# A change to a kernel

A Trainium2 kernel in Tile for eight cores. Each change is traced through the code before it is run; then its result is given, and at the end why.

## The inputs

From the reference program:

~~~python
kernel_name = 'mk_seq_preln_d1_jaxref_r4_332231'
_drawn_inputs = setup_float32
def setup_float32(seed: int=0):
    np.random.seed(seed)
    _w = jnp.asarray
    def _L0_attn_setup():
        import jax, jax.numpy as jnp
        import numpy as np
        B, S, QD = (2, 1024, 512)
        H, D = (32, 64)
        INNER = H * D
        key = jax.random.key(0)
        ks = jax.random.split(key, 6)
        scale = 1.0 / np.sqrt(QD)
        return {'hidden_states': jax.random.normal(ks[0], (B, S, QD), dtype=jnp.float32), 'Wq': jax.random.normal(ks[1], (QD, INNER), dtype=jnp.float32) * scale, 'Wk': jax.random.normal(ks[2], (QD, INNER), dtype=jnp.float32) * scale, 'Wv': jax.random.normal(ks[3], (QD, INNER), dtype=jnp.float32) * scale, 'Wo': jax.random.normal(ks[4], (INNER, QD), dtype=jnp.float32) * (1.0 / np.sqrt(INNER)), 'bo': jax.random.normal(ks[5], (QD,), dtype=jnp.float32) * 0.01}
    _L0_attn_in = _L0_attn_setup()
    def _L0_ffn_setup():
        import jax, jax.numpy as jnp
        import numpy as np
        E, TOP_K, D, H = (8, 2, 512, 352)
        B, S = (2, 512)
        key = jax.random.key(0)
        ks = jax.random.split(key, 8)
        x = jax.random.normal(ks[0], (B, S, D), dtype=jnp.float32)
        gate_w = jax.random.normal(ks[1], (E, D), dtype=jnp.float32) * (1.0 / np.sqrt(D))
        gate_b = jax.random.normal(ks[2], (E,), dtype=jnp.float32) * 0.01
        bias = jnp.zeros((E,), dtype=jnp.float32)
        w1 = jax.random.normal(ks[3], (E, H, D), dtype=jnp.float32) * (1.0 / np.sqrt(D))
        b1 = jax.random.normal(ks[4], (E, H), dtype=jnp.float32) * 0.01
        w2 = jax.random.normal(ks[5], (E, D, H), dtype=jnp.float32) * (1.0 / np.sqrt(H))
        b2 = jax.random.normal(ks[6], (E, D), dtype=jnp.float32) * 0.01
        return {'x': x, 'gate_w': gate_w, 'gate_b': gate_b, 'bias': bias, 'w1': w1, 'b1': b1, 'w2': w2, 'b2': b2}
    _L0_ffn_in = _L0_ffn_setup()
    _d = {'L0_attn_hidden_states': _L0_attn_in['hidden_states'], 'L0_attn_Wq': _L0_attn_in['Wq'], 'L0_attn_Wk': _L0_attn_in['Wk'], 'L0_attn_Wv': _L0_attn_in['Wv'], 'L0_attn_Wo': _L0_attn_in['Wo'], 'L0_attn_bo': _L0_attn_in['bo'], 'L0_ffn_gate_w': _L0_ffn_in['gate_w'], 'L0_ffn_gate_b': _L0_ffn_in['gate_b'], 'L0_ffn_bias': _L0_ffn_in['bias'], 'L0_ffn_w1': _L0_ffn_in['w1'], 'L0_ffn_b1': _L0_ffn_in['b1'], 'L0_ffn_w2': _L0_ffn_in['w2'], 'L0_ffn_b2': _L0_ffn_in['b2']}
    _x0 = _d['L0_attn_hidden_states']
    _d['L0_attn_hidden_states'] = jax.random.normal(jax.random.fold_in(jax.random.key(0), 1), (1, 2048, 512), dtype=_x0.dtype)
    del _x0
    return _d
def setup_float32(seed=0):
    import zlib
    import numpy as np
    out = dict(_drawn_inputs(seed))
    spreads = {'L0_ffn_bias': (0.0, 0.1)}
    factors = {'L0_ffn_b1': 8.0, 'L0_ffn_b2': 8.0}
    for name, (base, spread) in spreads.items():
        noise = np.random.default_rng([zlib.crc32(name.encode()), seed]).standard_normal(out[name].shape)
        drawn = base * np.exp(spread * noise) if base else spread * noise
        out[name] = jnp.asarray(drawn.astype(out[name].dtype))
    for name, factor in factors.items():
        out[name] = (out[name] * factor).astype(out[name].dtype)
    return out
def setup_inputs():
    return {k: jnp.asarray(v).astype(jnp.bfloat16) for k, v in setup_float32(0).items()}
~~~

## The kernel

This version passes the check below.

~~~python
from contextlib import ExitStack
from concourse import bass, mybir
F32 = mybir.dt.float32
BF16 = mybir.dt.bfloat16
U32 = mybir.dt.uint32
ALU = mybir.AluOpType
ACT = mybir.ActivationFunctionType
ENG = mybir.EngineType
CORES = ("core_a", "core_b", "hbm")
G = 2816
NT = 22
def input_shard_spec():
    return {
        "L0_attn_hidden_states": (None, CORES, None),
        "L0_ffn_w1": (None, None, CORES),
        "L0_ffn_w2": (None, CORES, None),
    }
def kernel(tc, ins, outs):
    nc = tc.nc
    x_d = ins["L0_attn_hidden_states"]
    out_d = outs[0]
    def after(later, earlier, why):
        tc.add_manual_dep(later.ins, earlier.ins.name,
                          mybir.DependencyInfo(mybir.DependencyClass.Sync, mybir.DependencyReason.DATA), reason=why)
    with ExitStack() as ctx:
        const = ctx.enter_context(tc.tile_pool(name="const", bufs=1))
        big = ctx.enter_context(tc.tile_pool(name="big", bufs=1))
        work = ctx.enter_context(tc.tile_pool(name="work", bufs=2))
        PS = bass.MemoryType.PSUM
        mm = ctx.enter_context(tc.tile_pool(name="mm", bufs=2, space=PS))
        nmp = ctx.enter_context(tc.tile_pool(name="nmp", bufs=2, space=PS))
        tpp = ctx.enter_context(tc.tile_pool(name="tpp", bufs=2, space=PS))
        ph1 = tc.alloc_tile_pool(name="ph1", bufs=1)
        kvr = big.tile([128, 1040], BF16, name="kvr")
        kvg = big.tile([128, 16, 65], BF16, name="kvg")
        w1a = big.tile([128, 4, G], BF16, name="w1a")
        w2a = big.tile([128, 8, NT, 64], BF16, name="w2a")
        og0 = big.tile([128, 8, 512], BF16, name="og0")
        PIECES = ((0, 4), (4, 6), (6, 8))
        og1 = [big.tile([128, 8, 64 * (b - a)], BF16, name=f"og1{a}") for a, b in PIECES]
        nc.scalar.preload_act_table_set("silu_and_others")
        xs = [const.tile([128, 512], BF16, name=f"xs{t}") for t in range(2)]
        for t in range(2):
            nc.sync.dma_start(out=xs[t][:], in_=x_d[0, t * 128:(t + 1) * 128, :])
        w = {}
        def load_w(nm, key, c, pool):
            tl = pool.tile([128, 4, 512], BF16, name=f"{nm}{c}")
            w[nm, c] = tl
            return nc.sync.dma_start(
                out=tl[:], in_=ins[key][:, c * 512:(c + 1) * 512].rearrange("(k p) n -> p k n", p=128))
        w1s = big.tile([128, NT, 64], BF16, name="w1s")
        w2s = big.tile([64, 8, 352], BF16, name="w2s")
        load_w("wk", "L0_attn_Wk", 0, ph1)
        load_w("wv", "L0_attn_Wv", 0, ph1)
        nc.sync.dma_start(out=w2s[:], in_=ins["L0_ffn_w2"].rearrange("e d h -> d e h"))
        last = None
        gw = const.tile([8, 512], BF16, name="gw")
        b1r = const.tile([NT, 128], BF16, name="b1r")
        b2s = const.tile([8, 512], BF16, name="b2s")
        bob = const.tile([128, 512], BF16, name="bob")
        gb2 = const.tile([128, 2, 8], BF16, name="gb2")
        for c in range(1, 4):
            load_w("wk", "L0_attn_Wk", c, ph1)
            if c == 2:
                nc.sync.dma_start(
                    out=w1s[:],
                    in_=ins["L0_ffn_w1"].rearrange("e h d -> (e h) d").rearrange("(t p) d -> p t d", p=128))
            load_w("wv", "L0_attn_Wv", c, ph1)
            if c == 3:
                nc.sync.dma_start(out=gw[:], in_=ins["L0_ffn_gate_w"][:, :])
                nc.sync.dma_start(out=b1r[:], in_=ins["L0_ffn_b1"][:, :].flatten().rearrange("(t p) -> t p", p=128))
                nc.sync.dma_start(out=bob[:], in_=ins["L0_attn_bo"][None, :].to_broadcast([128, 512]))
                nc.sync.dma_start(out=b2s[:], in_=ins["L0_ffn_b2"][:, :])
                nc.sync.dma_start(out=gb2[:, 0, :], in_=ins["L0_ffn_gate_b"][None, :].to_broadcast([128, 8]))
                nc.sync.dma_start(out=gb2[:, 1, :], in_=ins["L0_ffn_bias"][None, :].to_broadcast([128, 8]))
        for c in range(4):
            last = load_w("wq", "L0_attn_Wq", c, big)
        ident = const.tile([128, 128], BF16, name="ident")
        nc.gpsimd.memset(ident[:], 1.0)
        nc.gpsimd.affine_select(out=ident[:], in_=ident[:], pattern=[[1, 128]], base=0, channel_multiplier=-1,
                                compare_op=ALU.is_equal, fill=0.0)
        neghalf = const.tile([128, 1], F32, name="neghalf")
        nc.gpsimd.memset(neghalf[:], -0.5)
        half = const.tile([128, 1], F32, name="half")
        nc.gpsimd.memset(half[:], 0.5)
        warm = const.tile([128, 512], BF16, name="warm")
        nc.vector.memset(warm[:], 0.0)
        def ln_stats(src):
            st = work.tile([128, 6], F32, name="st")
            mv = work.tile([128, 2], F32, name="mv")
            rs = work.tile([128, 2], F32, name="rs")
            nc.vector.bn_stats(out=st[:], in_=src)
            nc.vector.bn_aggr(out=mv[:], in_=st[:])
            nc.vector.tensor_scalar_add(rs[:, 1:2], mv[:, 1:2], 1e-5)
            nc.gpsimd.tensor_tensor(rs[:, 0:1], rs[:, 1:2], neghalf[:], ALU.pow)
            return mv, rs
        xnT = big.tile([128, 4, 256], BF16, name="xnT")
        xn = []
        rs1 = [const.tile([128, 1], F32, name=f"rs1{t}") for t in range(2)]
        clamp = [const.tile([128, 1], F32, name=f"clamp{t}") for t in range(2)]
        for t in range(2):
            st = work.tile([128, 6], F32, name="st")
            mv = work.tile([128, 2], F32, name="mv")
            nc.vector.bn_stats(out=st[:], in_=xs[t][:])
            nc.vector.bn_aggr(out=mv[:], in_=st[:])
            xn.append(work.tile([128, 512], BF16, name="xn"))
            nc.vector.tensor_scalar_sub(xn[t][:], xs[t][:], mv[:, 0:1])
            v = work.tile([128, 1], F32, name="v")
            nc.vector.tensor_scalar_add(v[:], mv[:, 1:2], 1e-5)
            nc.gpsimd.tensor_tensor(rs1[t][:], v[:], neghalf[:], ALU.pow)
            nc.gpsimd.tensor_tensor(clamp[t][:], v[:], half[:], ALU.pow)
            nc.gpsimd.tensor_scalar_mul(clamp[t][:], clamp[t][:], 1e-6)
        K = [ph1.tile([128, 2048], BF16, name=f"K{t}") for t in range(2)]
        V = [ph1.tile([128, 16, 130], BF16, name=f"V{t}") for t in range(2)]
        for t in range(2):
            nc.gpsimd.memset(V[t][:].rearrange("p a (h e) -> p (a h) e", h=2)[:, :, 64:65], 1.0)
        sched = tc.manual_schedule(engines={ENG.PE})
        ctx.enter_context(sched)
        cc = ctx.enter_context(tc.collective(
            replica_groups=[list(range(8))],
            shared_outs=[kvr[:], kvg[:], w1a[:], w2a[:], og0[:], *[o[:] for o in og1]], sems=8))
        s_a2a, s_ag, s_w1, s_w2, s_o0, *s_o1 = cc.sems
        ps = mm.tile([128, 512], F32, name="ps")
        for i in range(8):
            nc.tensor.matmul(ps[:], lhsT=warm[:, 0:128], rhs=warm[:], start=True, stop=True)
        for t in range(2):
            tp = tpp.tile([128, 4, 128], BF16, name="tp")
            for k in range(4):
                nc.tensor.transpose(tp[:, k, :], xn[t][:, k * 128:(k + 1) * 128], ident[:])
            nc.scalar.copy(out=xnT[:, :, t * 128:(t + 1) * 128], in_=tp[:])
        pay = big.tile([128, 16, 65], BF16, name="pay")
        def proj_k(c):
            for t in range(2):
                ps = mm.tile([128, 512], F32, name="ps")
                for k in range(4):
                    nc.tensor.matmul(ps[:], lhsT=xnT[:, k, t * 128:(t + 1) * 128], rhs=w["wk", c][:, k, :],
                                     start=k == 0, stop=k == 3)
                nc.scalar.activation(out=K[t][:, c * 512:(c + 1) * 512], in_=ps[:], func=ACT.Relu,
                                     scale=rs1[t][:, 0:1])
        def proj_v(c):
            for t in range(2):
                ps = mm.tile([128, 512], F32, name="ps")
                for k in range(4):
                    nc.tensor.matmul(ps[:], lhsT=xnT[:, k, t * 128:(t + 1) * 128], rhs=w["wv", c][:, k, :],
                                     start=k == 0, stop=k == 3)
                nc.vector.tensor_scalar_mul(
                    V[t][:].rearrange("p a (h e) -> p (a h) e", h=2)[:, 8 * c:8 * c + 8, 0:64],
                    ps[:].rearrange("p (a e) -> p a e", a=8), rs1[t][:, 0:1])
        def kvpairs(c):
            ps = nmp.tile([128, 2, 512], F32, name="nm")
            for i in range(4):
                p = 4 * c + i
                for t in range(2):
                    for h in range(2):
                        nc.tensor.matmul(ps[64 * h:64 * h + 64, 0, 65 * i:65 * i + 65],
                                         lhsT=K[t][:, p * 128 + 64 * h:p * 128 + 64 * h + 64],
                                         rhs=V[t][:, p, 65 * h:65 * h + 65], start=t == 0, stop=t == 1,
                                         tile_position=(0, 64 * h))
            nc.vector.tensor_copy(out=pay[:, 4 * c:4 * c + 4, :],
                                  in_=ps[:, 0, 0:260].rearrange("p (a e) -> p a e", a=4))
        w2t = big.tile([128, NT, 64], BF16, name="w2t")
        w2sf = w2s[:].rearrange("p e h -> p (e h)")
        w1t = big.tile([64, G], BF16, name="w1t")
        def w2_tr(b):
            tp = tpp.tile([128, 11, 64], BF16, name="tp")
            for t in range(11):
                g = b * 11 + t
                nc.tensor.transpose(tp[:, t, :], w2sf[:, g * 128:(g + 1) * 128], ident[0:64, 0:64])
            nc.scalar.copy(out=w2t[:, b * 11:b * 11 + 11, :], in_=tp[:])
        def w1_tr(b):
            lo, hi = b * 8, min(NT, b * 8 + 8)
            tp = tpp.tile([128, 8, 128], BF16, name="tp")
            for t in range(lo, hi):
                nc.tensor.transpose(tp[0:64, t - lo, :], w1s[:, t, :], ident[:])
            nc.scalar.copy(out=w1t[:, lo * 128:hi * 128], in_=tp[0:64, 0:hi - lo, :].rearrange("p a b -> p (a b)"))
        proj_k(0)
        proj_v(0)
        proj_k(1)
        w2_tr(0)
        proj_v(1)
        kvpairs(0)
        w2_tr(1)
        proj_k(2)
        proj_v(2)
        kvpairs(1)
        proj_k(3)
        w1_tr(0)
        proj_v(3)
        w1_tr(1)
        kvpairs(2)
        w1_tr(2)
        n1 = 0
        def send_w1(k, dep):
            n = cc.remote_dma_broadcast_einops(w1a[:, k, :], w1t[16 * k:16 * k + 16, :], remote_sem=s_w1,
                                               repeat="R p c -> S (R p) c")
            after(cc.last_trigger, dep, "behind the loads")
            return n
        n1 += send_w1(0, last)
        selsum = const.tile([128, 16], BF16, name="selsum")
        sel32 = const.tile([128, 16], F32, name="sel32")
        nc.vector.reduce_sum(out=sel32[:], in_=ident[:].rearrange("a (r p) -> a p r", p=16), axis=mybir.AxisListType.X)
        nc.vector.tensor_copy(out=selsum[:], in_=sel32[:])
        selE = const.tile([8, 8, 128], BF16, name="selE")
        nc.gpsimd.memset(selE[:], 1.0)
        nc.gpsimd.affine_select(out=selE[:], in_=selE[:], pattern=[[1, 8], [0, 128]], base=0, channel_multiplier=-1,
                                compare_op=ALU.is_equal, fill=0.0)
        iota8 = const.tile([128, 8], F32, name="iota8")
        nc.gpsimd.iota(iota8[:], pattern=[[1, 8]], base=0, channel_multiplier=0, allow_small_or_imprecise_dtypes=True)
        xb = [const.tile([128, 512], F32, name=f"xb{t}") for t in range(2)]
        for t in range(2):
            nc.gpsimd.tensor_add(xb[t][:], xs[t][:], bob[:])
        gb = const.tile([128, 8], F32, name="gb")
        nc.gpsimd.tensor_add(gb[:], gb2[:, 0, :], gb2[:, 1, :])
        gwp = const.tile([8, 4, 8, 16], BF16, name="gwp")
        nc.gpsimd.tensor_copy(out=gwp[:], in_=gw[:].rearrange("e (r k q) -> e k r q", r=8, k=4))
        gwT = const.tile([128, 4, 8], BF16, name="gwT")
        b1T = const.tile([128, NT], F32, name="b1T")
        tp = tpp.tile([128, 4 * 8 + NT], BF16, name="tp")
        for k in range(4):
            nc.tensor.transpose(tp[:, 8 * k:8 * k + 8], gwp[:, k, :, :].rearrange("e r q -> e (r q)"), ident[0:8, 0:8])
        nc.tensor.transpose(tp[:, 32:32 + NT], b1r[:], ident[0:NT, 0:NT])
        nc.vector.tensor_copy(out=gwT[:].rearrange("p a b -> p (a b)"), in_=tp[:, 0:32])
        nc.vector.tensor_copy(out=b1T[:], in_=tp[:, 32:32 + NT])
        qT = big.tile([128, 16, 256], BF16, name="qT")
        def qproj(j):
            ps = mm.tile([128, 2, 256], F32, name="ps")
            for i in range(2):
                p = 2 * j + i
                for k in range(4):
                    nc.tensor.matmul(ps[:, i, :], lhsT=w["wq", p // 4][:, k, (p % 4) * 128:(p % 4 + 1) * 128],
                                     rhs=xnT[:, k, :], start=k == 0, stop=k == 3)
            nc.scalar.activation(out=qT[:, 2 * j:2 * j + 2, :], in_=ps[:], func=ACT.Relu)
        qproj(0)
        kvpairs(3)
        ph1.release()
        ph2 = ctx.enter_context(tc.tile_pool(name="ph2", bufs=1, reuse_waits="tile"))
        n = cc.remote_dma_broadcast_einops(kvr[:], pay[:].rearrange("p a e -> p (a e)"), remote_sem=s_a2a,
                                           rearrange="R (S p) c -> S (R p) c")
        x1 = cc.last_trigger
        cc.wait_inc(s_a2a, n, acquire=[kvr[:]])
        wo = []
        for c in range(4):
            wo.append(big.tile([128, 4, 512], BF16, name=f"wo{c}"))
        def load_wo(c, dep):
            d = nc.sync.dma_start(
                out=wo[c][:],
                in_=ins["L0_attn_Wo"][c * 512:(c + 1) * 512, :].rearrange("(k p) n -> p k n", p=128))
            after(d, dep, "behind the exchange")
            return d
        load_wo(0, x1)
        for j in range(1, 4):
            qproj(j)
        kv16 = big.tile([16, 1040], BF16, name="kv16")
        ps = nmp.tile([128, 2, 512], F32, name="nm")
        ps2 = mm.tile([128, 512], F32, name="ps")
        for i, (lo, n) in enumerate(((0, 512), (512, 512), (1024, 16))):
            o = ps[0:16, i, 0:n] if i < 2 else ps2[0:16, 0:n]
            nc.tensor.matmul(o, lhsT=selsum[:], rhs=kvr[:, lo:lo + n], start=True, stop=True)
        nc.vector.tensor_copy(out=kv16[:, 0:1024], in_=ps[0:16, :, :].rearrange("p a b -> p (a b)"))
        nc.vector.tensor_copy(out=kv16[:, 1024:1040], in_=ps2[0:16, 0:16])
        n = cc.remote_dma_broadcast_einops(kvg[:].rearrange("p a e -> p (a e)"), kv16[:], remote_sem=s_ag,
                                           repeat="R p c -> S (R p) c")
        x2t = cc.last_trigger
        cc.wait_inc(s_ag, n, acquire=[kvg[:]])
        for c in range(1, 4):
            d = load_wo(c, x2t)
        for k in range(1, 4):
            n1 += send_w1(k, d)
        cc.wait_inc(s_w1, n1, acquire=[w1a[:]])
        n2 = cc.remote_dma_broadcast_einops(
            w2a[:].rearrange("p r a b -> p r (a b)"), w2t[:].rearrange("p a b -> p (a b)"), remote_sem=s_w2,
            repeat="R p c -> S p R c")
        cc.wait_inc(s_w2, n2, acquire=[w2a[:]])
        qproj(4)
        qproj(5)
        aT = [ph2.tile([128, 16, 128], BF16, name=f"aT{t}") for t in range(2)]
        aN = [ph2.tile([128, 16, 2, 64], BF16, name=f"aN{t}") for t in range(2)]
        def attn(t, p0, n):
            ps = nmp.tile([128, 2, 512], F32, name="nm")
            for i in range(n):
                for h in range(2):
                    nc.tensor.matmul(ps[:, h, 65 * i:65 * i + 65],
                                     lhsT=qT[64 * h:64 * h + 64, p0 + i, t * 128:(t + 1) * 128],
                                     rhs=kvg[64 * h:64 * h + 64, p0 + i, :], start=True, stop=True,
                                     tile_position=(64 * h, 0))
            pv = ps[:, :, 0:65 * n].rearrange("p h (a e) -> p h a e", e=65)
            rc = work.tile([128, 2, 6], F32, name="rc")
            nc.vector.tensor_scalar_max(rc[:, :, 0:n], pv[:, :, :, 64], clamp[t][:, 0:1])
            nc.vector.reciprocal(rc[:, :, 0:n], rc[:, :, 0:n])
            nc.vector.tensor_mul(aN[t][:, p0:p0 + n, :, :].rearrange("p a h e -> p h a e"), pv[:, :, :, 0:64],
                                 rc[:, :, 0:n].unsqueeze(3).to_broadcast([128, 2, n, 64]))
        def attn_tr(t, b):
            tp = tpp.tile([128, 8, 128], BF16, name="tp")
            for i in range(8):
                nc.tensor.transpose(tp[:, i, :], aN[t][:, b * 8 + i, :, :].rearrange("p h e -> p (h e)"), ident[:])
            nc.scalar.copy(out=aT[t][:, b * 8:b * 8 + 8, :], in_=tp[:])
        x2 = [ph2.tile([128, 512], F32, name=f"x2{t}") for t in range(2)]
        xT = [ph2.tile([128, 4, 128], BF16, name=f"xT{t}") for t in range(2)]
        xTl = [ph2.tile([128, 4, 128], BF16, name=f"xTl{t}") for t in range(2)]
        cT = [ph2.tile([8, 128], BF16, name=f"cT{t}") for t in range(2)]
        cb = [ph2.tile([128, 8, 128], BF16, name=f"cb{t}") for t in range(2)]
        hs = [ph2.tile([128, NT, 128], BF16, name=f"hs{t}") for t in range(2)]
        hw = [ph2.tile([128, NT, 128], BF16, name=f"hw{t}") for t in range(2)]
        acc = {}
        def wo_mm(t, lo, hi):
            if lo == 0:
                acc[t] = mm.tile([128, 512], F32, name="ps")
            for p in range(lo, hi):
                nc.tensor.matmul(acc[t][:], lhsT=aT[t][:, p, :], rhs=wo[p // 4][:, p % 4, :],
                                 start=p == 0, stop=p == 15)
        hilo = {}
        def ln2(t):
            nc.vector.tensor_add(x2[t][:], acc[t][:], xb[t][:])
            mv, rs = ln_stats(x2[t][:])
            hi = work.tile([128, 4, 8, 16], BF16, name="hi")
            lo = work.tile([128, 4, 8, 16], BF16, name="lo")
            perm = "p (r k q) -> p k r q"
            nc.vector.tensor_scalar(out=hi[:], in0=x2[t][:].rearrange(perm, r=8, k=4), scalar1=mv[:, 0:1],
                                    scalar2=rs[:, 0:1], op0=ALU.subtract, op1=ALU.mult)
            x32 = work.tile([128, 512], F32, name="x32")
            nc.gpsimd.tensor_scalar(out=x32[:], in0=x2[t][:], scalar1=mv[:, 0:1], scalar2=rs[:, 0:1],
                                    op0=ALU.subtract, op1=ALU.mult)
            nc.gpsimd.tensor_sub(lo[:], x32[:].rearrange(perm, r=8, k=4), hi[:])
            hilo[t] = hi, lo
        def ln2_tr(t, which):
            src, dst = hilo[t][which], (xT, xTl)[which][t]
            tp = tpp.tile([128, 4, 128], BF16, name="tp")
            for k in range(4):
                nc.tensor.transpose(tp[:, k, :], src[:, k, :, :].rearrange("p r q -> p (r q)"), ident[:])
            nc.scalar.copy(out=dst[:], in_=tp[:])
        cbl = {}
        def score(t):
            sps = tpp.tile([128, 8], F32, name="tp")
            n = 0
            for src in (xT[t], xTl[t]):
                for k in range(4):
                    nc.tensor.matmul(sps[:], lhsT=src[:, k, :], rhs=gwT[:, k, :], start=n == 0, stop=n == 7)
                    n += 1
            sc = work.tile([128, 8], F32, name="sc")
            nc.vector.tensor_add(sc[:], sps[:], gb[:])
            m8 = work.tile([128, 8], F32, name="m8")
            ix = work.tile([128, 8], U32, name="ix")
            ixf = work.tile([128, 2], F32, name="ixf")
            nc.vector.max(out=m8[:], in_=sc[:])
            df = work.tile([128, 1], F32, name="df")
            nc.vector.tensor_sub(df[:], m8[:, 0:1], m8[:, 1:2])
            nc.vector.max_index(out=ix[:], in_max=m8[:], in_values=sc[:])
            nc.vector.tensor_copy(out=ixf[:], in_=ix[:, 0:2])
            th = work.tile([128, 1], F32, name="th")
            nc.scalar.activation(out=th[:], in_=df[:], func=ACT.Tanh, scale=0.5)
            pp = work.tile([128, 2], F32, name="pp")
            nc.vector.tensor_scalar(out=pp[:, 0:1], in0=th[:], scalar1=0.5, scalar2=0.5, op0=ALU.mult, op1=ALU.add)
            nc.vector.tensor_scalar(out=pp[:, 1:2], in0=th[:], scalar1=-0.5, scalar2=0.5, op0=ALU.mult, op1=ALU.add)
            c1 = work.tile([128, 8], F32, name="c1")
            c2 = work.tile([128, 8], F32, name="c2")
            cbl[t] = work.tile([128, 8], BF16, name="cb16")
            nc.vector.tensor_scalar(out=c1[:], in0=iota8[:], scalar1=ixf[:, 0:1], scalar2=pp[:, 0:1],
                                    op0=ALU.is_equal, op1=ALU.mult)
            nc.vector.tensor_scalar(out=c2[:], in0=iota8[:], scalar1=ixf[:, 1:2], scalar2=pp[:, 1:2],
                                    op0=ALU.is_equal, op1=ALU.mult)
            nc.vector.tensor_add(cbl[t][:], c1[:], c2[:])
        def comb_t(t):
            tp = tpp.tile([8, 128], BF16, name="tp")
            nc.tensor.transpose(tp[:], cbl[t][:], ident[:])
            nc.vector.tensor_copy(out=cT[t][:], in_=tp[:])
        def comb_b(t):
            ps = nmp.tile([128, 8, 128], F32, name="nm")
            for e in range(8):
                nc.tensor.matmul(ps[:, e, :], lhsT=selE[:, e, :], rhs=cT[t][:], start=True, stop=True)
            nc.scalar.copy(out=cb[t][:], in_=ps[:])
        def s1(t, b):
            lo, hi = 4 * b, min(NT, 4 * b + 4)
            ps = mm.tile([128, 4, 128], F32, name="ps")
            for tt in range(lo, hi):
                for k in range(4):
                    nc.tensor.matmul(ps[:, tt - lo, :], lhsT=w1a[:, k, tt * 128:(tt + 1) * 128], rhs=xT[t][:, k, :],
                                     start=k == 0, stop=k == 3)
            for tt in range(lo, hi):
                nc.scalar.activation(out=hs[t][:, tt, :], in_=ps[:, tt - lo, :], func=ACT.Silu, bias=b1T[:, tt:tt + 1])
        def weigh(t):
            for tt in range(NT):
                e0, e1 = (tt * 128) // 352, (tt * 128 + 127) // 352
                nc.vector.tensor_mul(hw[t][:, tt, :], hs[t][:, tt, :], cb[t][:, e1, :])
                if e0 != e1:
                    a = e1 * 352 - tt * 128
                    nc.vector.tensor_mul(hw[t][0:a, tt, :], hs[t][0:a, tt, :], cb[t][0:a, e0, :])
        def s2(t, r0, r1):
            n = r1 - r0
            ps = nmp.tile([128, 2, 512], F32, name="nm")
            o = ps[:, 0, 0:64 * n]
            nc.tensor.matmul(o, lhsT=cT[t][:], rhs=b2s[:, 64 * r0:64 * r1], start=True, stop=False)
            for tt in range(NT):
                nc.tensor.matmul(o.rearrange("p (r d) -> p r d", r=n), lhsT=hw[t][:, tt, :],
                                 rhs=w2a[:, r0:r1, tt, :], start=False, stop=tt == NT - 1)
            ob = work.tile([128, 512], BF16, name="ob")
            nc.vector.tensor_add(ob[:, 0:64 * n], o, x2[t][:, 64 * r0:64 * r1])
            return ob
        def emit(t, ob, c0, c1, og, s):
            n = cc.remote_dma_broadcast_einops(og[:], ob[:, 0:c1 - c0], remote_sem=s, repeat="R p c -> S p R c")
            cc.wait_inc(s, n, acquire=[og[:]])
            nc.sync.dma_start(out=out_d[0, :, c0:c1].rearrange("(r t p) d -> t p r d", r=8, t=2)[t], in_=og[:])
        attn(0, 0, 6)
        attn(0, 6, 6)
        qproj(6)
        qproj(7)
        attn(0, 12, 4)
        attn_tr(0, 0)
        attn(1, 0, 6)
        attn_tr(0, 1)
        wo_mm(0, 0, 8)
        attn(1, 6, 6)
        wo_mm(0, 8, 12)
        attn(1, 12, 4)
        attn_tr(1, 0)
        wo_mm(0, 12, 16)
        attn_tr(1, 1)
        ln2(0)
        wo_mm(1, 0, 16)
        ln2(1)
        ln2_tr(0, 0)
        s1(0, 0)
        s1(0, 1)
        ln2_tr(0, 1)
        s1(0, 2)
        score(0)
        s1(0, 3)
        ln2_tr(1, 0)
        s1(0, 4)
        comb_t(0)
        s1(0, 5)
        comb_b(0)
        weigh(0)
        s1(1, 0)
        ln2_tr(1, 1)
        s1(1, 1)
        score(1)
        ob = s2(0, 0, 8)
        emit(0, ob, 0, 512, og0, s_o0)
        comb_t(1)
        s1(1, 2)
        comb_b(1)
        s1(1, 3)
        s1(1, 4)
        s1(1, 5)
        weigh(1)
        for (r0, r1), og, sem in zip(PIECES, og1, s_o1):
            emit(1, s2(1, r0, r1), 64 * r0, 64 * r1, og, sem)
~~~

## The check

Each version is built for the chip and then run in the instruction-level simulator with its race detector on. The run must end, and the outputs must be finite and agree with the reference within bounds. A version can fail by a data race, a semaphore race, a deadlock, NaN or inf, wrong values, a read of memory that it has not written, or a refusal by the build. The simulator fills memory that was never written with NaN and refuses most reads of bytes that still belong to an earlier tile. Tile gives a tile its slot at its first write; tiles of one tag take their slots in the order in which the code first writes them, while other ready work may be reordered; a deadlock over slots is found when the kernel is built.

## Change 1, to the kernel above

~~~diff
--- before.py
+++ after.py
@@ -48,29 +48,35 @@
             w[nm, c] = tl
             return nc.sync.dma_start(
                 out=tl[:], in_=ins[key][:, c * 512:(c + 1) * 512].rearrange("(k p) n -> p k n", p=128))
-        w1s = big.tile([128, NT, 64], BF16, name="w1s")
-        w2s = big.tile([64, 8, 352], BF16, name="w2s")
+        w1s = big.tile([128, 11, 2, 64], BF16, name="w1s")
+        w2s = big.tile([128, 4, 352], BF16, name="w2s")
         load_w("wk", "L0_attn_Wk", 0, ph1)
         load_w("wv", "L0_attn_Wv", 0, ph1)
-        nc.sync.dma_start(out=w2s[:], in_=ins["L0_ffn_w2"].rearrange("e d h -> d e h"))
+        for a in range(2):
+            nc.sync.dma_start(out=w2s[64 * a:64 * a + 64, :, :],
+                              in_=ins["L0_ffn_w2"][4 * a:4 * a + 4].rearrange("e d h -> d e h"))
         last = None
         gw = const.tile([8, 512], BF16, name="gw")
-        b1r = const.tile([NT, 128], BF16, name="b1r")
-        b2s = const.tile([8, 512], BF16, name="b2s")
+        b1r = const.tile([128, 128], BF16, name="b1r")
+        b2s = const.tile([128, 512], BF16, name="b2s")
+        nc.vector.memset(b1r[:], 0.0)
+        nc.vector.memset(b2s[:], 0.0)
         bob = const.tile([128, 512], BF16, name="bob")
         gb2 = const.tile([128, 2, 8], BF16, name="gb2")
         for c in range(1, 4):
             load_w("wk", "L0_attn_Wk", c, ph1)
             if c == 2:
-                nc.sync.dma_start(
-                    out=w1s[:],
-                    in_=ins["L0_ffn_w1"].rearrange("e h d -> (e h) d").rearrange("(t p) d -> p t d", p=128))
+                for a in range(2):
+                    nc.sync.dma_start(
+                        out=w1s[:, :, a, :],
+                        in_=ins["L0_ffn_w1"][4 * a:4 * a + 4].rearrange("e h d -> (e h) d").rearrange(
+                            "(j p) d -> p j d", p=128))
             load_w("wv", "L0_attn_Wv", c, ph1)
             if c == 3:
                 nc.sync.dma_start(out=gw[:], in_=ins["L0_ffn_gate_w"][:, :])
-                nc.sync.dma_start(out=b1r[:], in_=ins["L0_ffn_b1"][:, :].flatten().rearrange("(t p) -> t p", p=128))
+                nc.sync.dma_start(out=b1r[0:NT, :], in_=ins["L0_ffn_b1"][:, :].flatten().rearrange("(t p) -> t p", p=128))
                 nc.sync.dma_start(out=bob[:], in_=ins["L0_attn_bo"][None, :].to_broadcast([128, 512]))
-                nc.sync.dma_start(out=b2s[:], in_=ins["L0_ffn_b2"][:, :])
+                nc.sync.dma_start(out=b2s[0:8, :], in_=ins["L0_ffn_b2"][:, :])
                 nc.sync.dma_start(out=gb2[:, 0, :], in_=ins["L0_ffn_gate_b"][None, :].to_broadcast([128, 8]))
                 nc.sync.dma_start(out=gb2[:, 1, :], in_=ins["L0_ffn_bias"][None, :].to_broadcast([128, 8]))
         for c in range(4):
@@ -146,61 +152,62 @@
                 nc.vector.tensor_scalar_mul(
                     V[t][:].rearrange("p a (h e) -> p (a h) e", h=2)[:, 8 * c:8 * c + 8, 0:64],
                     ps[:].rearrange("p (a e) -> p a e", a=8), rs1[t][:, 0:1])
-        def kvpairs(c):
+        def kvpairs(g):
             ps = nmp.tile([128, 2, 512], F32, name="nm")
-            for i in range(4):
-                p = 4 * c + i
-                for t in range(2):
-                    for h in range(2):
-                        nc.tensor.matmul(ps[64 * h:64 * h + 64, 0, 65 * i:65 * i + 65],
-                                         lhsT=K[t][:, p * 128 + 64 * h:p * 128 + 64 * h + 64],
-                                         rhs=V[t][:, p, 65 * h:65 * h + 65], start=t == 0, stop=t == 1,
-                                         tile_position=(0, 64 * h))
-            nc.vector.tensor_copy(out=pay[:, 4 * c:4 * c + 4, :],
-                                  in_=ps[:, 0, 0:260].rearrange("p (a e) -> p a e", a=4))
+            for c in range(2):
+                for i in range(4):
+                    p = 8 * g + 4 * c + i
+                    for t in range(2):
+                        for h in range(2):
+                            nc.tensor.matmul(ps[64 * h:64 * h + 64, c, 65 * i:65 * i + 65],
+                                             lhsT=K[t][:, p * 128 + 64 * h:p * 128 + 64 * h + 64],
+                                             rhs=V[t][:, p, 65 * h:65 * h + 65], start=t == 0, stop=t == 1,
+                                             tile_position=(0, 64 * h))
+            nc.vector.tensor_copy(out=pay[:, 8 * g:8 * g + 8, :].rearrange("p (c a) e -> p c (a e)", c=2),
+                                  in_=ps[:, :, 0:260])
         w2t = big.tile([128, NT, 64], BF16, name="w2t")
         w2sf = w2s[:].rearrange("p e h -> p (e h)")
-        w1t = big.tile([64, G], BF16, name="w1t")
+        w1t = big.tile([128, 11, 128], BF16, name="w1t")
+        HALVES = ((0, 6), (6, 11))
         def w2_tr(b):
-            tp = tpp.tile([128, 11, 64], BF16, name="tp")
-            for t in range(11):
-                g = b * 11 + t
-                nc.tensor.transpose(tp[:, t, :], w2sf[:, g * 128:(g + 1) * 128], ident[0:64, 0:64])
-            nc.scalar.copy(out=w2t[:, b * 11:b * 11 + 11, :], in_=tp[:])
+            lo, hi = HALVES[b]
+            tp = tpp.tile([128, 6, 128], BF16, name="tp")
+            for j in range(lo, hi):
+                nc.tensor.transpose(tp[:, j - lo, :], w2sf[:, j * 128:(j + 1) * 128], ident[:])
+            nc.scalar.copy(out=w2t[:].rearrange("p (a j) d -> p j a d", a=2)[:, lo:hi, :, :],
+                           in_=tp[:, 0:hi - lo, :].rearrange("p j (a d) -> p j a d", a=2))
         def w1_tr(b):
-            lo, hi = b * 8, min(NT, b * 8 + 8)
-            tp = tpp.tile([128, 8, 128], BF16, name="tp")
-            for t in range(lo, hi):
-                nc.tensor.transpose(tp[0:64, t - lo, :], w1s[:, t, :], ident[:])
-            nc.scalar.copy(out=w1t[:, lo * 128:hi * 128], in_=tp[0:64, 0:hi - lo, :].rearrange("p a b -> p (a b)"))
+            lo, hi = HALVES[b]
+            tp = tpp.tile([128, 6, 128], BF16, name="tp")
+            for j in range(lo, hi):
+                nc.tensor.transpose(tp[:, j - lo, :], w1s[:, j, :, :].rearrange("p a d -> p (a d)"), ident[:])
+            nc.vector.tensor_copy(out=w1t[:, lo:hi, :], in_=tp[:, 0:hi - lo, :])
         proj_k(0)
         proj_v(0)
         proj_k(1)
+        proj_v(1)
         w2_tr(0)
-        proj_v(1)
+        proj_k(2)
         kvpairs(0)
+        proj_v(2)
         w2_tr(1)
-        proj_k(2)
-        proj_v(2)
-        kvpairs(1)
         proj_k(3)
-        w1_tr(0)
         proj_v(3)
-        w1_tr(1)
-        kvpairs(2)
-        w1_tr(2)
         n1 = 0
-        def send_w1(k, dep):
-            n = cc.remote_dma_broadcast_einops(w1a[:, k, :], w1t[16 * k:16 * k + 16, :], remote_sem=s_w1,
-                                               repeat="R p c -> S (R p) c")
-            after(cc.last_trigger, dep, "behind the loads")
+        def send_w1(kk, dep=None):
+            a, k = divmod(kk, 4)
+            n = cc.remote_dma_broadcast_einops(
+                w1a[:, k, a * 1408:a * 1408 + 1408],
+                w1t[16 * kk:16 * kk + 16, :, :].rearrange("p j c -> p (j c)"), remote_sem=s_w1,
+                repeat="R p c -> S (R p) c")
+            if dep is not None:
+                after(cc.last_trigger, dep, "behind the loads")
             return n
-        n1 += send_w1(0, last)
         selsum = const.tile([128, 16], BF16, name="selsum")
         sel32 = const.tile([128, 16], F32, name="sel32")
         nc.vector.reduce_sum(out=sel32[:], in_=ident[:].rearrange("a (r p) -> a p r", p=16), axis=mybir.AxisListType.X)
         nc.vector.tensor_copy(out=selsum[:], in_=sel32[:])
-        selE = const.tile([8, 8, 128], BF16, name="selE")
+        selE = const.tile([128, 8, 128], BF16, name="selE")
         nc.gpsimd.memset(selE[:], 1.0)
         nc.gpsimd.affine_select(out=selE[:], in_=selE[:], pattern=[[1, 8], [0, 128]], base=0, channel_multiplier=-1,
                                 compare_op=ALU.is_equal, fill=0.0)
@@ -211,16 +218,23 @@
             nc.gpsimd.tensor_add(xb[t][:], xs[t][:], bob[:])
         gb = const.tile([128, 8], F32, name="gb")
         nc.gpsimd.tensor_add(gb[:], gb2[:, 0, :], gb2[:, 1, :])
-        gwp = const.tile([8, 4, 8, 16], BF16, name="gwp")
-        nc.gpsimd.tensor_copy(out=gwp[:], in_=gw[:].rearrange("e (r k q) -> e k r q", r=8, k=4))
+        gwp = const.tile([128, 4, 8, 16], BF16, name="gwp")
+        nc.gpsimd.memset(gwp[:], 0.0)
+        nc.gpsimd.tensor_copy(out=gwp[0:8], in_=gw[:].rearrange("e (r k q) -> e k r q", r=8, k=4))
+        cT = [const.tile([128, 128], BF16, name=f"cT{t}") for t in range(2)]
+        cbl = [const.tile([128, 128], BF16, name=f"cbl{t}") for t in range(2)]
+        for t in range(2):
+            nc.gpsimd.memset(cbl[t][:], 0.0)
         gwT = const.tile([128, 4, 8], BF16, name="gwT")
         b1T = const.tile([128, NT], F32, name="b1T")
-        tp = tpp.tile([128, 4 * 8 + NT], BF16, name="tp")
-        for k in range(4):
-            nc.tensor.transpose(tp[:, 8 * k:8 * k + 8], gwp[:, k, :, :].rearrange("e r q -> e (r q)"), ident[0:8, 0:8])
-        nc.tensor.transpose(tp[:, 32:32 + NT], b1r[:], ident[0:NT, 0:NT])
-        nc.vector.tensor_copy(out=gwT[:].rearrange("p a b -> p (a b)"), in_=tp[:, 0:32])
-        nc.vector.tensor_copy(out=b1T[:], in_=tp[:, 32:32 + NT])
+        def small_tr():
+            tp = tpp.tile([128, 4 * 8 + NT], F32, name="tp")
+            for k in range(4):
+                nc.tensor.matmul(tp[:, 8 * k:8 * k + 8], lhsT=gwp[:, k, :, :].rearrange("e r q -> e (r q)"),
+                                 rhs=ident[:, 0:8], start=True, stop=True)
+            nc.tensor.matmul(tp[:, 32:32 + NT], lhsT=b1r[:], rhs=ident[:, 0:NT], start=True, stop=True)
+            nc.vector.tensor_copy(out=gwT[:].rearrange("p a b -> p (a b)"), in_=tp[:, 0:32])
+            nc.vector.tensor_copy(out=b1T[:], in_=tp[:, 32:32 + NT])
         qT = big.tile([128, 16, 256], BF16, name="qT")
         def qproj(j):
             ps = mm.tile([128, 2, 256], F32, name="ps")
@@ -231,32 +245,37 @@
                                      rhs=xnT[:, k, :], start=k == 0, stop=k == 3)
             nc.scalar.activation(out=qT[:, 2 * j:2 * j + 2, :], in_=ps[:], func=ACT.Relu)
         qproj(0)
-        kvpairs(3)
+        kvpairs(1)
         ph1.release()
         ph2 = ctx.enter_context(tc.tile_pool(name="ph2", bufs=1, reuse_waits="tile"))
-        n = cc.remote_dma_broadcast_einops(kvr[:], pay[:].rearrange("p a e -> p (a e)"), remote_sem=s_a2a,
-                                           rearrange="R (S p) c -> S (R p) c")
-        x1 = cc.last_trigger
-        cc.wait_inc(s_a2a, n, acquire=[kvr[:]])
         wo = []
         for c in range(4):
             wo.append(big.tile([128, 4, 512], BF16, name=f"wo{c}"))
-        def load_wo(c, dep):
+        def load_wo(c, dep=None):
             d = nc.sync.dma_start(
                 out=wo[c][:],
                 in_=ins["L0_attn_Wo"][c * 512:(c + 1) * 512, :].rearrange("(k p) n -> p k n", p=128))
-            after(d, dep, "behind the exchange")
+            if dep is not None:
+                after(d, dep, "behind the exchange")
             return d
-        load_wo(0, x1)
-        for j in range(1, 4):
-            qproj(j)
+        load_wo(0)
+        n = cc.remote_dma_broadcast_einops(kvr[:], pay[:].rearrange("p a e -> p (a e)"), remote_sem=s_a2a,
+                                           rearrange="R (S p) c -> S (R p) c")
+        cc.wait_inc(s_a2a, n, acquire=[kvr[:]])
+        w1_tr(0)
+        qproj(1)
+        w1_tr(1)
+        qproj(2)
+        small_tr()
+        n1 = send_w1(0)
         kv16 = big.tile([16, 1040], BF16, name="kv16")
         ps = nmp.tile([128, 2, 512], F32, name="nm")
         ps2 = mm.tile([128, 512], F32, name="ps")
         for i, (lo, n) in enumerate(((0, 512), (512, 512), (1024, 16))):
             o = ps[0:16, i, 0:n] if i < 2 else ps2[0:16, 0:n]
             nc.tensor.matmul(o, lhsT=selsum[:], rhs=kvr[:, lo:lo + n], start=True, stop=True)
-        nc.vector.tensor_copy(out=kv16[:, 0:1024], in_=ps[0:16, :, :].rearrange("p a b -> p (a b)"))
+        nc.scalar.copy(out=kv16[:, 0:512], in_=ps[0:16, 0, :])
+        nc.vector.tensor_copy(out=kv16[:, 512:1024], in_=ps[0:16, 1, :])
         nc.vector.tensor_copy(out=kv16[:, 1024:1040], in_=ps2[0:16, 0:16])
         n = cc.remote_dma_broadcast_einops(kvg[:].rearrange("p a e -> p (a e)"), kv16[:], remote_sem=s_ag,
                                            repeat="R p c -> S (R p) c")
@@ -264,13 +283,16 @@
         cc.wait_inc(s_ag, n, acquire=[kvg[:]])
         for c in range(1, 4):
             d = load_wo(c, x2t)
-        for k in range(1, 4):
-            n1 += send_w1(k, d)
+        for kk in range(1, 3):
+            n1 += send_w1(kk)
+        for kk in range(3, 8):
+            n1 += send_w1(kk, d)
         cc.wait_inc(s_w1, n1, acquire=[w1a[:]])
         n2 = cc.remote_dma_broadcast_einops(
             w2a[:].rearrange("p r a b -> p r (a b)"), w2t[:].rearrange("p a b -> p (a b)"), remote_sem=s_w2,
             repeat="R p c -> S p R c")
         cc.wait_inc(s_w2, n2, acquire=[w2a[:]])
+        qproj(3)
         qproj(4)
         qproj(5)
         aT = [ph2.tile([128, 16, 128], BF16, name=f"aT{t}") for t in range(2)]
@@ -295,12 +317,11 @@
                 nc.tensor.transpose(tp[:, i, :], aN[t][:, b * 8 + i, :, :].rearrange("p h e -> p (h e)"), ident[:])
             nc.scalar.copy(out=aT[t][:, b * 8:b * 8 + 8, :], in_=tp[:])
         x2 = [ph2.tile([128, 512], F32, name=f"x2{t}") for t in range(2)]
-        xT = [ph2.tile([128, 4, 128], BF16, name=f"xT{t}") for t in range(2)]
-        xTl = [ph2.tile([128, 4, 128], BF16, name=f"xTl{t}") for t in range(2)]
-        cT = [ph2.tile([8, 128], BF16, name=f"cT{t}") for t in range(2)]
+        xT = ph2.tile([128, 4, 2, 128], BF16, name="xT")
+        xTl = ph2.tile([128, 4, 2, 128], BF16, name="xTl")
         cb = [ph2.tile([128, 8, 128], BF16, name=f"cb{t}") for t in range(2)]
-        hs = [ph2.tile([128, NT, 128], BF16, name=f"hs{t}") for t in range(2)]
-        hw = [ph2.tile([128, NT, 128], BF16, name=f"hw{t}") for t in range(2)]
+        hs = ph2.tile([128, NT, 2, 128], BF16, name="hs")
+        hw = ph2.tile([128, NT, 2, 128], BF16, name="hw")
         acc = {}
         def wo_mm(t, lo, hi):
             if lo == 0:
@@ -318,23 +339,25 @@
             nc.vector.tensor_scalar(out=hi[:], in0=x2[t][:].rearrange(perm, r=8, k=4), scalar1=mv[:, 0:1],
                                     scalar2=rs[:, 0:1], op0=ALU.subtract, op1=ALU.mult)
             x32 = work.tile([128, 512], F32, name="x32")
-            nc.gpsimd.tensor_scalar(out=x32[:], in0=x2[t][:], scalar1=mv[:, 0:1], scalar2=rs[:, 0:1],
+            nc.vector.tensor_scalar(out=x32[:], in0=x2[t][:], scalar1=mv[:, 0:1], scalar2=rs[:, 0:1],
                                     op0=ALU.subtract, op1=ALU.mult)
-            nc.gpsimd.tensor_sub(lo[:], x32[:].rearrange(perm, r=8, k=4), hi[:])
+            nc.vector.tensor_sub(lo[:], x32[:].rearrange(perm, r=8, k=4), hi[:])
             hilo[t] = hi, lo
         def ln2_tr(t, which):
-            src, dst = hilo[t][which], (xT, xTl)[which][t]
+            src, dst = hilo[t][which], (xT, xTl)[which]
             tp = tpp.tile([128, 4, 128], BF16, name="tp")
             for k in range(4):
                 nc.tensor.transpose(tp[:, k, :], src[:, k, :, :].rearrange("p r q -> p (r q)"), ident[:])
-            nc.scalar.copy(out=dst[:], in_=tp[:])
-        cbl = {}
+            if t == 0 and which == 0:
+                nc.scalar.copy(out=dst[:, :, t, :], in_=tp[:])
+            else:
+                nc.vector.tensor_copy(out=dst[:, :, t, :], in_=tp[:])
         def score(t):
             sps = tpp.tile([128, 8], F32, name="tp")
             n = 0
-            for src in (xT[t], xTl[t]):
-                for k in range(4):
-                    nc.tensor.matmul(sps[:], lhsT=src[:, k, :], rhs=gwT[:, k, :], start=n == 0, stop=n == 7)
+            for src in (xT, xTl):
+                for k in range(4):
+                    nc.tensor.matmul(sps[:], lhsT=src[:, k, t, :], rhs=gwT[:, k, :], start=n == 0, stop=n == 7)
                     n += 1
             sc = work.tile([128, 8], F32, name="sc")
             nc.vector.tensor_add(sc[:], sps[:], gb[:])
@@ -353,44 +376,53 @@
             nc.vector.tensor_scalar(out=pp[:, 1:2], in0=th[:], scalar1=-0.5, scalar2=0.5, op0=ALU.mult, op1=ALU.add)
             c1 = work.tile([128, 8], F32, name="c1")
             c2 = work.tile([128, 8], F32, name="c2")
-            cbl[t] = work.tile([128, 8], BF16, name="cb16")
             nc.vector.tensor_scalar(out=c1[:], in0=iota8[:], scalar1=ixf[:, 0:1], scalar2=pp[:, 0:1],
                                     op0=ALU.is_equal, op1=ALU.mult)
             nc.vector.tensor_scalar(out=c2[:], in0=iota8[:], scalar1=ixf[:, 1:2], scalar2=pp[:, 1:2],
                                     op0=ALU.is_equal, op1=ALU.mult)
-            nc.vector.tensor_add(cbl[t][:], c1[:], c2[:])
+            nc.vector.tensor_add(cbl[t][:, 0:8], c1[:], c2[:])
         def comb_t(t):
-            tp = tpp.tile([8, 128], BF16, name="tp")
+            tp = tpp.tile([128, 128], BF16, name="tp")
             nc.tensor.transpose(tp[:], cbl[t][:], ident[:])
             nc.vector.tensor_copy(out=cT[t][:], in_=tp[:])
         def comb_b(t):
             ps = nmp.tile([128, 8, 128], F32, name="nm")
             for e in range(8):
                 nc.tensor.matmul(ps[:, e, :], lhsT=selE[:, e, :], rhs=cT[t][:], start=True, stop=True)
-            nc.scalar.copy(out=cb[t][:], in_=ps[:])
+            nc.vector.tensor_copy(out=cb[t][:], in_=ps[:])
         def s1(t, b):
-            lo, hi = 4 * b, min(NT, 4 * b + 4)
+            lo = 4 * b
             ps = mm.tile([128, 4, 128], F32, name="ps")
-            for tt in range(lo, hi):
-                for k in range(4):
-                    nc.tensor.matmul(ps[:, tt - lo, :], lhsT=w1a[:, k, tt * 128:(tt + 1) * 128], rhs=xT[t][:, k, :],
+            for tt in range(lo, lo + 4):
+                for k in range(4):
+                    nc.tensor.matmul(ps[:, tt - lo, :], lhsT=w1a[:, k, tt * 128:(tt + 1) * 128], rhs=xT[:, k, t, :],
                                      start=k == 0, stop=k == 3)
-            for tt in range(lo, hi):
-                nc.scalar.activation(out=hs[t][:, tt, :], in_=ps[:, tt - lo, :], func=ACT.Silu, bias=b1T[:, tt:tt + 1])
+            for tt in range(lo, lo + 4):
+                nc.scalar.activation(out=hs[:, tt, t, :], in_=ps[:, tt - lo, :], func=ACT.Silu,
+                                     bias=b1T[:, tt:tt + 1])
+        def s1j(lo):
+            ps = mm.tile([128, 2, 256], F32, name="ps")
+            for tt in range(lo, lo + 2):
+                for k in range(4):
+                    nc.tensor.matmul(ps[:, tt - lo, :], lhsT=w1a[:, k, tt * 128:(tt + 1) * 128],
+                                     rhs=xT[:, k, :, :].rearrange("p t c -> p (t c)"), start=k == 0, stop=k == 3)
+            for tt in range(lo, lo + 2):
+                nc.scalar.activation(out=hs[:, tt, :, :].rearrange("p t c -> p (t c)"), in_=ps[:, tt - lo, :],
+                                     func=ACT.Silu, bias=b1T[:, tt:tt + 1])
         def weigh(t):
             for tt in range(NT):
                 e0, e1 = (tt * 128) // 352, (tt * 128 + 127) // 352
-                nc.vector.tensor_mul(hw[t][:, tt, :], hs[t][:, tt, :], cb[t][:, e1, :])
+                nc.vector.tensor_mul(hw[:, tt, t, :], hs[:, tt, t, :], cb[t][:, e1, :])
                 if e0 != e1:
                     a = e1 * 352 - tt * 128
-                    nc.vector.tensor_mul(hw[t][0:a, tt, :], hs[t][0:a, tt, :], cb[t][0:a, e0, :])
+                    nc.vector.tensor_mul(hw[0:a, tt, t, :], hs[0:a, tt, t, :], cb[t][0:a, e0, :])
         def s2(t, r0, r1):
             n = r1 - r0
             ps = nmp.tile([128, 2, 512], F32, name="nm")
             o = ps[:, 0, 0:64 * n]
             nc.tensor.matmul(o, lhsT=cT[t][:], rhs=b2s[:, 64 * r0:64 * r1], start=True, stop=False)
             for tt in range(NT):
-                nc.tensor.matmul(o.rearrange("p (r d) -> p r d", r=n), lhsT=hw[t][:, tt, :],
+                nc.tensor.matmul(o.rearrange("p (r d) -> p r d", r=n), lhsT=hw[:, tt, t, :],
                                  rhs=w2a[:, r0:r1, tt, :], start=False, stop=tt == NT - 1)
             ob = work.tile([128, 512], BF16, name="ob")
             nc.vector.tensor_add(ob[:, 0:64 * n], o, x2[t][:, 64 * r0:64 * r1])
@@ -415,33 +447,32 @@
         wo_mm(0, 12, 16)
         attn_tr(1, 1)
         ln2(0)
-        wo_mm(1, 0, 16)
+        wo_mm(1, 0, 12)
+        ln2_tr(0, 0)
+        wo_mm(1, 12, 16)
         ln2(1)
-        ln2_tr(0, 0)
         s1(0, 0)
         s1(0, 1)
         ln2_tr(0, 1)
         s1(0, 2)
         score(0)
-        s1(0, 3)
         ln2_tr(1, 0)
-        s1(0, 4)
+        s1(1, 0)
         comb_t(0)
-        s1(0, 5)
+        s1(1, 1)
         comb_b(0)
+        ln2_tr(1, 1)
+        s1(1, 2)
+        score(1)
+        s1j(12)
+        s1j(14)
         weigh(0)
-        s1(1, 0)
-        ln2_tr(1, 1)
-        s1(1, 1)
-        score(1)
-        ob = s2(0, 0, 8)
-        emit(0, ob, 0, 512, og0, s_o0)
+        s1j(16)
         comb_t(1)
-        s1(1, 2)
+        s1j(18)
         comb_b(1)
-        s1(1, 3)
-        s1(1, 4)
-        s1(1, 5)
+        s1j(20)
+        emit(0, s2(0, 0, 8), 0, 512, og0, s_o0)
         weigh(1)
         for (r0, r1), og, sem in zip(PIECES, og1, s_o1):
             emit(1, s2(1, r0, r1), 64 * r0, 64 * r1, og, sem)
~~~

### Trace

1. The diff, hunk by hunk.
   - Loads: `w1s` becomes [128, 11, 2, 64] and `w2s` [128, 4, 352], each loaded by two DMAs. `b1r` and `b2s` grow to 128 partitions, with memsets.
   - `kvpairs(g)` fills both banks of an "nm" tile. `w2_tr` and `w1_tr` use `HALVES` and a [128, 6, 128] "tp" tile. `w1t` becomes [128, 11, 128].
   - `send_w1(kk)` runs eight times instead of four, on `s_w1`. `selE`, `gwp`, `cT` and `cbl` take 128 partitions; the last two sit in `const`.
   - `small_tr` replaces transposes by matmuls. `load_wo(0)` loses its dependency; `w1_tr`, `qproj` and the sends move.
   - `xT`, `xTl`, `hs` and `hw` become single tiles with a t axis. `x32`/`lo` and several PSUM copies go to VectorE.
   - `s1` covers four tt per call and `s1j(lo)` covers two tt for both t. The call list at the end is reordered.

2. Weight loads. The shard of w1 is (8, 352, 64); `[4a:4a+4]` flattens to 1408 rows, 11 × 128, giving [128, 11, 64] into `w1s[:, :, a, :]`. The shard of w2 is (8, 64, 352); each half gives [64, 4, 352] into partitions 64a..64a+63. Both halves together cover every byte, so the shapes close.

3. Does the w2 transpose land right? `w2sf` has 1408 columns, 11 blocks. Block j transposes to 128 rows by (a d). The target `"p (a j) d -> p j a d"` puts it at index a·11 + j. Row a·1408 + j·128 + p is (a·11 + j)·128 + p, so this is the old order. `HALVES` covers 0..5 and 6..10, and the tile takes 6·128·2 = 1536 bytes, one bank. Closed.

4. Does w1 land right? `w1t` partition 64a + d holds column d of half a. For kk = 0, (a, k) = (0, 0) and rows 0..15; for kk = 5, (1, 1) and rows 80..95 = 64 + 16; for kk = 7, (1, 3) and rows 112..127. The destination `w1a[:, k, a*1408:a*1408+1408]` has 11·128 = 1408 columns. Partition R·16 + p holds feature 64R + 16k + p, which matches `"p (r k q) -> p k r q"`. Closed.

5. Is the count on `s_w1` right? `n1 = send_w1(0)` counts one, `range(1, 3)` two, `range(3, 8)` five: eight sends, and one `cc.wait_inc(s_w1, n1, acquire=[w1a[:]])` waits for the total. No partial value is waited on. Sources are written by `w1_tr(0)` and `w1_tr(1)` before the first send. Sends 3..7 depend on `d`, a load behind `x2t`, which was triggered earlier. No cycle.

6. `kvpairs`. `kvpairs(0)` needs pairs 0..7: K columns 0..1023 and V from `proj_v(0)`, `proj_v(1)`, all issued before it. `kvpairs(1)` needs 8..15, after `proj_v(3)`. Bank c holds 4·65 = 260 columns. Within a bank the two h groups lie in different quadrants, so the Trainium skill's PSUM page allows both to use the start flag while open: a start clears bits only in the bank and quadrants written. Each i finishes before the next i starts there. Copy shapes: [128, 2, 260] on both sides. Closed.

7. Are the padded operands finite? `b1r` and `b2s` are zeroed before the partial loads. `gwp` is memset and `[0:8]` copied; its matmul with `ident[:, 0:8]` gives gwp[e, rq]. `selE` keeps 1 only where e equals the partition, so rows 8..127 are zero. `cbl[t]` is memset, and `score` writes columns 0..7, so transposed `cT` rows 8..127 are zero. All 128-row contractions close.

8. Space. `w2s` and `w1t` each fall from 5632 to 2816 bytes per partition; `cT` moves, and `cbl` adds 512. The total falls. PSUM stays at 2 + 4 + 2 banks.

9. `xT` reads. `ln2_tr(0, 0)` precedes `s1(0, 0)`; `ln2_tr(1, 0)` precedes `s1(1, 0)` and `s1j(12)`; `ln2_tr(0, 1)` precedes `score(0)`, and `ln2_tr(1, 1)` precedes `score(1)`. `ln2_tr(0, 0)` sits inside the accumulation into `acc[1]`, but writes a "tp" bank, not that bank. Closed.

10. Who writes `hs`, and when? `s1(t, b)` writes tt = 4b..4b+3: `s1(0, 0..2)` gives tt 0..11 for t = 0, and `s1(1, 0..2)` the same for t = 1. `s1j(12)` gives 12, 13; `s1j(14)` gives 14, 15; `s1j(16)`, `s1j(18)`, `s1j(20)` give 16..21. All 22 are covered by the end.

11. Are they covered before they are read? The new call order is `s1j(12)`, `s1j(14)`, `weigh(0)`, `s1j(16)`, `comb_t(1)`, `s1j(18)`, `comb_b(1)`, `s1j(20)`. `weigh(0)` still runs `for tt in range(NT):` with `nc.vector.tensor_mul(hw[:, tt, t, :], hs[:, tt, t, :], cb[t][:, e1, :])`.
    - First trip tt = 0: written by `s1(0, 0)`. Trip 11: by `s1(0, 2)`. Trip 15: by `s1j(14)`.
    - Trip 16: `hs[:, 16, 0, :]` has no writer yet in code order. Trips 17..21 likewise; `s1j(16)` is traced only after the whole loop.

12. Could a dependency still hold the read back? Dependencies come from the order in which accesses are traced. The later `activation` into `hs[:, 16, ...]` becomes a write after the read, so it waits for the multiply rather than feeding it. In the old list all of `s1(0, 0)`..`s1(0, 5)` preceded `weigh(0)`, and `hs[0]` was full. The new joint blocks moved tt 16..21 behind it. Nothing rewrites `hw[:, 16..21, 0, :]` afterwards.

13. What do those bytes hold? `hs` received its slot at `s1(0, 0)`, but bytes for tt 16..21 are untouched by this tile. `ph2` follows `ph1.release()` and reuses its area. `ph1` is 32768 + 8192 + 8320 = 49280 bytes; `ph2` is 8192 (aT) + 8192 (aN) + 4096 (x2) + 4096 (xT, xTl) + 4096 (cb) + 11264 (hs) + 11264 (hw) = 51200. If laid out in declaration order, `hs` starts at 28672 and ends at 39936, inside old `ph1` bytes (weights, K, V). The check refuses most reads of bytes that still belong to an earlier tile. Bytes never written would instead be NaN, but the overlap makes the first case likelier.

14. Remaining places. `weigh(1)` follows `s1j(20)` and `comb_b(1)`, so it is complete. `s2(0, 0, 8)` follows `weigh(0)` and would take the stale products; the emits and their semaphores are unchanged. VectorE copies from "tp" and "nm" each take one PSUM input and write SBUF, which is legal.

15. Weighing. The only fault found is certain on every schedule: `weigh(0)` reads `hs` for tt 16..21, t = 0, before `s1j(16)`, `s1j(18)` and `s1j(20)` write it. It should be met as a read of bytes not yet written by this tile; wrong values or NaN would be only its later consequences.

Verdict before the run: it reads memory that it has not written, or goes out of bounds (chance of passing: 3 in 100).

### Result

The version read memory that it had not written, or went out of bounds.

~~~text
concourse.bass_interp.WorkerFailure: Worker process crashed during simulation: 1 (exit code 1), 2 (exit code 1), 3 (exit code 1), 4 (exit code 1), 5 (exit code 1), 6 (exit code 1), 7 (exit code 1), 8 (exit code 1)
Worker 1 raised RuntimeError: Attempt to read data for sbuf tensor hs_577 (id: 89) accessed memory that's potentially conflicting with
- K1_208 (line 119, id: 53)
(The other workers' errors are in this exception's `raised`, and on stderr.)
~~~

## Why change 1 failed

Another version passed the same check. Against the failing version:

~~~diff
--- before.py
+++ after.py
@@ -409,8 +409,8 @@
             for tt in range(lo, lo + 2):
                 nc.scalar.activation(out=hs[:, tt, :, :].rearrange("p t c -> p (t c)"), in_=ps[:, tt - lo, :],
                                      func=ACT.Silu, bias=b1T[:, tt:tt + 1])
-        def weigh(t):
-            for tt in range(NT):
+        def weigh(t, lo, hi):
+            for tt in range(lo, hi):
                 e0, e1 = (tt * 128) // 352, (tt * 128 + 127) // 352
                 nc.vector.tensor_mul(hw[:, tt, t, :], hs[:, tt, t, :], cb[t][:, e1, :])
                 if e0 != e1:
@@ -466,13 +466,14 @@
         score(1)
         s1j(12)
         s1j(14)
-        weigh(0)
+        weigh(0, 0, 16)
         s1j(16)
         comb_t(1)
         s1j(18)
         comb_b(1)
         s1j(20)
+        weigh(0, 16, NT)
         emit(0, s2(0, 0, 8), 0, 512, og0, s_o0)
-        weigh(1)
+        weigh(1, 0, NT)
         for (r0, r1), og, sem in zip(PIECES, og1, s_o1):
             emit(1, s2(1, r0, r1), 64 * r0, 64 * r1, og, sem)
~~~

`weigh(0)` loops `for tt in range(NT)`, 22 trips, but is called right after `s1j(14)`. By then t = 0 of `hs` holds tt 0..11 from `s1(0, 0)`..`s1(0, 2)` and 12..15 from `s1j(12)` and `s1j(14)`. Trip 16 reads `hs[:, 16, 0, :]`, which only the later `s1j(16)` writes; 17..21 are missing too. Tile takes dependencies from traced order, so that activation becomes a write after the read.

The deciding rule, from the check, is that the simulator refuses most reads of bytes that still belong to an earlier tile. `ph2` follows `ph1.release()`. If both pools are laid out in declaration order, `hs` starts at 28672 and tt 16 at 28672 + 16·512 = 36864; `K1` starts at 32768 + 4096 = 36864. That fits the message's `hs_577` against `K1_208`; the layout is likely, not printed.

The passing kernel ran all six `s1(0, ...)` calls before `weigh(0)`. The repair's `weigh(t, lo, hi)`, `weigh(0, 0, 16)` and, after `s1j(20)`, `weigh(0, 16, NT)` put every writer first, which cures it.

A chip would be harmed (not run): by the code, the t = 0 half of `hw` for tt 16..21 would be made from old bytes, never remade, and summed by `s2(0, 0, 8)`.

The trace in hindsight. Step 11 decided it: trips 0..15 have writers traced earlier and trip 16 has none. Step 12 closed the way out, since the later activation waits for the multiply instead of feeding it. Step 13 rested on an assumed declaration-order layout, and said so; its sums recount to 49280 and 51200, with `hs` from 28672 to 39936. The message names `K1`, where that layout puts tt 16, so it settles the doubt between another tile's bytes and NaN. The later version, with the other edits kept, passed the check, so the closed steps on transposes, sends and padding stand for the simulator.

To carry over. When blocks that fill a tile are split or reordered around a consumer that loops over the whole tile, list which indices have a writer traced before the consumer's call and compare them with its loop bounds.
